# A change to a kernel

A Trainium2 kernel in raw Bass. Each change is traced through the code before it is run; then its result is given, and at the end why.

## The inputs

From the reference program:

~~~python
kernel_name = 'mk_flamingo_gated_d1_seqx_r2_9a48d0'
~~~

The reference program's inputs, by name, type and shape:

~~~text
x: float32 [16, 224, 512]
ctx_1024: float32 [16, 750, 512]
g_xattn: float32 [1]
g_ffn: float32 [1]
L0_ffn_gate_w: float32 [512, 8]
L0_ffn_w1: float32 [8, 512, 256]
L0_ffn_w2: float32 [8, 256, 512]
L0_ffn_w3: float32 [8, 512, 256]
~~~

## The kernel

This version passes the check below. Parts that the changes do not touch are left out, as marked.

~~~python
import concourse.bass as bass
from concourse import mybir
from contextlib import ExitStack
import numpy as np
F32 = mybir.dt.float32
I32 = mybir.dt.int32
U32 = mybir.dt.uint32
ALU = mybir.AluOpType
ACT = mybir.ActivationFunctionType
AX = mybir.AxisListType
B, S, D = 16, 224, 512
C = 750
E, HID, TOPK = 8, 256, 2
T = B * S
EPS = 1e-5
P = 128
TT = S // 2
CR, NC = 125, 6
KD = D // P
KH = HID // P
EB = T // P
TRASH = E * EB
NB = (T * TOPK) // P + E - 1
AHEAD = 2
NBM = NB + AHEAD
RING = 6
assert (NB - AHEAD - 1) % RING == 0
def hold(eng, sem, value):
    eng.wait_ge(sem, value)
    eng.nop(nofuse=True)
class Seq:
    def __init__(self, eng, sem, base=0):
        self.eng, self.sem, self.base, self.n = eng, sem, base, 0
    def done(self, ins):
        self.n += 1
        return ins.then_inc(self.sem, 1)
    def settle(self):
        hold(self.eng, self.sem, self.base + self.n)
def build(nc, x, ctx, g_xattn, g_ffn, gate_w, w1, w2, w3, out):
    xf_dram = nc.dram_tensor("xf_rows", (T + P, D), F32).ap()
    table = nc.dram_tensor("route_table", ((TRASH + 1) * P, 2), I32).ap()
    st = ExitStack()
    with st:
        def sb(name, shape, dt=F32):
            return st.enter_context(nc.sbuf_tensor(name, shape, dt))
        def ps(name, shape, dt=F32):
            return st.enter_context(nc.psum_tensor(name, shape, dt))
        def sem(name):
            return st.enter_context(nc.semaphore(name))
        w13 = sb("w13", [P, E * KD * 2 * HID])
        w2s = sb("w2s", [P, E * KH * D])
        gate = sb("gate", [P, KD, E])
        ident = sb("ident", [P, P])
        lower = sb("lower", [TT, TT])
        ones = sb("ones", [TT, P])
        zeros = sb("zeros", [P, D])
        iota_e = sb("iota_e", [TT, E])
        ebase = sb("ebase", [TT, E])
        tok = sb("tok", [TT, 2])
        neg_half = sb("neg_half", [TT, 4])
        euler = sb("euler", [TT, 2 * E])
        init_i = sb("init_i", [P, TRASH + 1], I32)
        init_t = sb("init_t", [P, TRASH + 1, 2], I32)
        g_raw = sb("g_raw", [P, 2])
        g_tanh = sb("g_tanh", [P, 2])
        ctx_sb = [sb(f"ctx{u}", [CR, NC, D]) for u in range(2)]
        ctxT = [sb(f"ctxT{u}", [P, KD, C]) for u in range(2)]
        x_sb = [sb(f"x{u}", [TT, 2, D]) for u in range(2)]
        xn = sb("xn", [TT, 2, D])
# ... lines 70 to 84 left out
        M = sb("M", [TT, 2, E])
        R = sb("R", [TT, 2, E])
# ... lines 87 to 103 left out
        bmap = sb("bmap", [1, 2, NBM], I32)
        meta = [sb(f"meta{n}", [P, 2], I32) for n in range(RING)]
        score = [meta[n][:, 1:2].bitcast(F32) for n in range(RING)]
        xg = [sb(f"xg{u}", [P, D]) for u in range(2)]
        xgT = [ctxT[u][:, 0, 0:KD * P] for u in range(2)]
        sg, hh, hhT = ctxT[0][:, 1, 0:HID], ctxT[1][:, 1, 0:HID], ctxT[0][:, 2, 0:KH * P]
        y_sb = [sb(f"y{u}", [P, D]) for u in range(2)]
        bank = [ps(f"bank{n}", [P, 512]) for n in range(8)]
        T_ps, H_ps, O_ps, X_ps, L_ps = bank[0:2], bank[2:4], bank[4:6], bank[6], bank[7]
        lg_ps, rk_ps = L_ps[0:TT, 0:2 * E], L_ps[0:TT, 64:64 + 2 * E]
        cnt_ps = L_ps[:, 128:128 + E]
        small_loaded = sem("small_loaded")
        consts = sem("consts")
# ... lines 117 to 119 left out
        table_ready = sem("table_ready")
        x_loaded = [sem(f"x_loaded{u}") for u in range(2)]
        ctx_loaded = [[sem(f"ctx_loaded{u}_{c}") for c in range(NC)] for u in range(2)]
        w_loaded = sem("w_loaded")
        ctxT_made, ctxT_ready = sem("ctxT_made"), sem("ctxT_ready")
        h_made, a_ready, attn_part = sem("h_made"), sem("a_ready"), sem("attn_part")
        xn_ready, xn_seen = sem("xn_ready"), sem("xn_seen")
# ... lines 127 to 137 left out
        meta_loaded = [sem(f"meta_loaded{n}") for n in range(RING)]
        gathered = [sem(f"gathered{u}") for u in range(2)]
        xgT_made, xgT_ready = sem("xgT_made"), sem("xgT_ready")
        up_made, sg_ready, hh_ready = sem("up_made"), sem("sg_ready"), sem("hh_ready")
        hhT_made, hhT_ready = sem("hhT_made"), sem("hhT_ready")
        y_made, y_ready = sem("y_made"), sem("y_ready")
        added = sem("added")
        def batches(eng, body):
            body(0, 0, 0)
            with eng.Fori(0, (B - 2) // 2) as it:
                body(it * 2 + 1, 1, it)
                body(it * 2 + 2, 0, it + 1)
            body(B - 1, 1, (B - 1) // 2)
        def blocks(eng, body):
            for b in range(AHEAD + 1):
                body(b, b, 0)
            with eng.Fori(0, (NB - AHEAD - 1) // RING) as it:
                for b in range(AHEAD + 1, AHEAD + 1 + RING):
                    body(it * RING + b, b % RING, it + b // RING)
        block = st.enter_context(nc.Block())
        @block.sync
        def _(sp):
            def load_x(i, u):
                sp.dma_start(x_sb[u][:, :, :], x[bass.ds(i * S, S), :].rearrange("(t p) d -> p t d", p=TT)).then_inc(x_loaded[u], 16)
            def load_ctx(i, u, c):
                sp.dma_start(ctx_sb[u][:, c, :], ctx[bass.ds(i * C + c * CR, CR), :]).then_inc(ctx_loaded[u][c], 16)
# ... lines 164 to 166 left out
            for n, g in enumerate((g_xattn, g_ffn)):
                sp.dma_start(g_raw[:, n:n + 1], g.rearrange("(a n) -> a n", a=1).to_broadcast([P, 1])).then_inc(small_loaded, 16)
            sp.dma_start(gate[:, :, :], gate_w.rearrange("(k p) e -> p k e", p=P)).then_inc(small_loaded, 16)
            load_x(1, 1)
            for c in range(NC):
                load_ctx(1, 1, c)
            sp.wait_ge(consts, 1)
            sp.dma_start(table.rearrange("(p n) c -> p n c", p=P), init_t[:, :, :]).then_inc(table_ready, 16)
            sp.dma_start(out[T:T + P, :], zeros[:, :]).then_inc(table_ready, 16)
            sp.dma_start(xf_dram[T:T + P, :], zeros[:, :]).then_inc(table_ready, 16)
            def load_weights(e):
                for src, at in ((w1, 0), (w3, HID)):
                    dst = w13[:, bass.ds(e * KD * 2 * HID, KD * 2 * HID)].rearrange("p (k n) -> p k n", k=KD)[:, :, at:at + HID]
                    sp.dma_start(dst, src[bass.ds(e * D, D), :].rearrange("(k p) n -> p k n", p=P)).then_inc(w_loaded, 16)
                dst = w2s[:, bass.ds(e * KH * D, KH * D)].rearrange("p (k n) -> p k n", k=KH)
                sp.dma_start(dst, w2[bass.ds(e * HID, HID), :].rearrange("(k p) n -> p k n", p=P)).then_inc(w_loaded, 16)
            def store_rows(j, v, hj):
                sp.wait_ge(x2_ready, j * 2 + 2)
                sp.dma_start(out[bass.ds(j * S, S), :].rearrange("(t p) d -> p t d", p=TT), x2[v][:, :, :]).then_inc(x2_stored[v], 16)
                sp.wait_ge(xf_ready, j * 2 + 2)
                sp.dma_start(xf_dram[bass.ds(j * S, S), :].rearrange("(t p) d -> p t d", p=TT), xf[v][:, :, :]).then_inc(xf_stored[v], 16)
            def step(i, u, h):
                first_, last = isinstance(i, int) and i == 0, isinstance(i, int) and i == B - 1
                if u == 0:
                    load_weights(h)
                if not first_:
                    sp.wait_ge(x2_ready, i * 2)
                    if not last:
                        load_x(i + 1, 1 - u)
                    store_rows(i - 1, 1 - u, None)
                if not last:
                    for c in range(NC):
                        sp.wait_ge(attn_part, i * NC + c + 1)
                        load_ctx(i + 2, u, c)
            step(0, 0, 0)
            with sp.Fori(0, (B - 4) // 2) as it:
                step(it * 2 + 1, 1, it)
                step(it * 2 + 2, 0, it + 1)
            step_tail = B - 3
            step(step_tail, 1, None)
            for i in (B - 2, B - 1):
                u = i % 2
                if u == 0:
                    load_weights(i // 2)
                sp.wait_ge(x2_ready, i * 2)
                if i < B - 1:
                    load_x(i + 1, 1 - u)
                store_rows(i - 1, 1 - u, None)
            store_rows(B - 1, 1, None)
            for v in range(2):
                sp.wait_ge(x2_stored[v], 16 * B // 2)
                sp.wait_ge(xf_stored[v], 16 * B // 2)
            sp.nop().then_inc(phase2, 1)
            sp.wait_ge(map_ready, 1)
            for v in range(2):
                sp.wait_ge(routed[v], 16 * 2 * TOPK * B // 2)
            def load_meta(b, n):
                if not (isinstance(b, int) and b < RING):
                    sp.wait_ge(added, b * 16 - (RING - 1) * 16)
                row = sp.value_load(bmap[0:1, 1, bass.ds(b, 1)], min_val=0, max_val=TRASH)
                sp.dma_start(meta[n][:, :], table[bass.ds(row * P, P), :]).then_inc(meta_loaded[n], 16)
# ... lines 228 to 232 left out
            for b in range(NBM - NBM % RING, NBM):
                load_meta(b, b % RING)
            sp.wait_ge(added, 16 * NB)
        @block.gpsimd
        def _(pool):
            seq = Seq(pool, pool_seq)
            g = nc.gpsimd
            seq.done(g.memset(ident[:, :], 0.0))
            seq.done(g.memset(lower[:, :], 1.0))
            seq.done(g.memset(ones[:, :], 1.0))
            seq.done(g.memset(zeros[:, :], 0.0))
            seq.done(g.memset(neg_half[:, :], -0.5))
            seq.done(g.memset(euler[:, :], float(np.e)))
            seq.done(g.memset(R[:, :, :], 0.0))
            seq.done(g.iota(iota_e[:, :], pattern=[[1, E]], base=0, channel_multiplier=0, allow_small_or_imprecise_dtypes=True))
            seq.done(g.iota(ebase[:, :], pattern=[[T, E]], base=0, channel_multiplier=0, allow_small_or_imprecise_dtypes=True))
            seq.done(g.iota(tok[:, :], pattern=[[TT, 2]], base=0, channel_multiplier=1, allow_small_or_imprecise_dtypes=True))
            seq.done(g.iota(bidx[:, :], pattern=[[1, NBM]], base=0, channel_multiplier=0, allow_small_or_imprecise_dtypes=True))
            seq.done(g.iota(init_i[:, :], pattern=[[1, TRASH + 1]], base=0, channel_multiplier=TRASH + 1))
            seq.done(g.memset(init_t[:, :, :], 0))
            seq.settle()
            seq.done(g.affine_select(out=ident[:, :], in_=ident[:, :], compare_op=ALU.not_equal, fill=1.0, base=0, pattern=[[-1, P]], channel_multiplier=1))
            seq.done(g.affine_select(out=lower[:, :], in_=lower[:, :], compare_op=ALU.is_gt, fill=0.0, base=0, pattern=[[1, TT]], channel_multiplier=-1))
            seq.settle()
            def inv_std(mv, at, ready, out_ready, n):
                hold(pool, ready, n)
                seq.done(g.tensor_scalar(ve[:, at:at + 2], mv[:, :, 1], EPS, None, ALU.add))
                seq.settle()
                g.tensor_tensor(rstd[:, at:at + 2], ve[:, at:at + 2], neg_half[:, at:at + 2], ALU.pow).then_inc(out_ready, 1)
            def route_batch(j, v, n):
                pool.wait_ge(dl_ready, n)
                g.tensor_tensor(ex[:, :, :].rearrange("p t e -> p (t e)"), euler[:, :], dl[:, :, :].rearrange("p t e -> p (t e)"), ALU.pow).then_inc(ex_ready, 1)
                hold(pool, route_ready, n)
                for t in range(2):
                    for k in range(TOPK):
                        m = t * TOPK + k
                        g.indirect_dma_start(out=table, out_offset=bass.IndirectOffsetOnAxis(ap=pos_i[v][:, m:m + 1], axis=0),
                                             in_=route[v][:, t, k, :], in_offset=None).then_inc(routed[v], 16)
            inv_std(mv1, 0, mv1_ready, rstd1_ready, 1)
            pool.wait_ge(table_ready, 48)
            def step(i, u, base):
                seq.base, seq.n = base, 0
                first_, last = isinstance(i, int) and i == 0, isinstance(i, int) and i == B - 1
                if not first_:
                    inv_std(mv2, 2, mv2_ready, rstd2_ready, i)
                if not last:
                    inv_std(mv1, 0, mv1_ready, rstd1_ready, i + 2)
                if not first_:
                    route_batch(i - 1, 1 - u, i)
                return seq.n
            at = seq.base + seq.n
            at += step(0, 0, at)
            PER = 2
            with pool.Fori(0, (B - 2) // 2) as it:
                assert step(it * 2 + 1, 1, it * (2 * PER) + at) == PER
                step(it * 2 + 2, 0, it * (2 * PER) + (at + PER))
            at += PER * (B - 2)
            at += step(B - 1, 1, at)
            seq.base, seq.n = at, 0
            inv_std(mv2, 2, mv2_ready, rstd2_ready, B)
            route_batch(B - 1, 1, B)
            pool.wait_ge(phase2, 1)
            for v in range(2):
                pool.wait_ge(routed[v], 16 * 2 * TOPK * B // 2)
            def gather(b, n, lap):
                hold(pool, meta_loaded[n], lap * 16 + 16)
                g.indirect_dma_start(out=xg[n % 2][:, :], out_offset=None, in_=xf_dram,
                                     in_offset=bass.IndirectOffsetOnAxis(ap=meta[n][:, 0:1], axis=0)).then_inc(gathered[n % 2], 16)
            def scatter(b, n):
                pool.wait_ge(y_ready, b + 1)
                if not (isinstance(b, int) and b == 0):
                    hold(pool, added, b * 16)
                g.indirect_dma_start(out=out, out_offset=bass.IndirectOffsetOnAxis(ap=meta[n][:, 0:1], axis=0),
                                     in_=y_sb[n % 2][:, :], in_offset=None, compute_op=ALU.add).then_inc(added, 16)
            for b in range(AHEAD):
                gather(b, b, 0)
            def step2(b, n, lap):
                pool.wait_ge(xgT_made, b + 1)
                gather(b + AHEAD, (n + AHEAD) % RING, lap + (n + AHEAD) // RING)
                if not (isinstance(b, int) and b == 0):
                    scatter(b - 1, (n - 1) % RING)
            blocks(pool, step2)
            scatter(NB - 1, (NB - 1) % RING)
            for u in range(2):
                pool.wait_ge(gathered[u], 16 * ((NBM + 1 - u) // 2))
            pool.wait_ge(added, 16 * NB)
        @block.scalar
        def _(act):
            a = nc.scalar
            act.wait_ge(small_loaded, 48)
            a.activation(g_tanh[:, :], g_raw[:, :], ACT.Tanh).then_inc(tanh_ready, 1)
            def ctxT_out(i, u, c):
                n = i * NC + c
                act.wait_ge(ctxT_made, n + 1)
                a.activation(ctxT[u][:, :, c * CR:(c + 1) * CR], T_ps[c % 2][:, 0:KD * CR].rearrange("p (k r) -> p k r", k=KD), ACT.Copy).then_inc(ctxT_ready, 1)
            def gelu(i, c):
                n = i * NC + c
                act.wait_ge(h_made, n + 1)
                if not (isinstance(i, int) and i == 0):
                    act.wait_ge(attn_part, n + 1 - NC)
                a.activation(aT[:, c, :], H_ps[c % 2][0:CR, 0:S], ACT.Gelu_apprx_tanh).then_inc(a_ready, 1)
            for c in range(NC):
                ctxT_out(0, 0, c)
            def step(i, u, h):
                last = isinstance(i, int) and i == B - 1
                for c in range(NC):
                    if not last:
                        ctxT_out(i + 1, 1 - u, c)
                    gelu(i, c)
            batches(act, step)
            def y_out(b, u):
                act.wait_ge(y_made, b + 1)
                if not (isinstance(b, int) and b < 2):
                    act.wait_ge(added, (b - 1) * 16)
                a.activation(y_sb[u][:, :], O_ps[u][:, :], ACT.Copy, scale=g_tanh[:, 1:2]).then_inc(y_ready, 1)
            def step2(b, n, lap):
                first_, u = isinstance(b, int) and b == 0, n % 2
                if not first_:
                    act.wait_ge(hhT_made, b)
                    a.activation(hhT, bank[6][:, 0:KH * P], ACT.Copy).then_inc(hhT_ready, 1)
                act.wait_ge(up_made, b + 1)
                if not first_:
                    act.wait_ge(hh_ready, b)
                a.activation(sg, H_ps[u][:, 0:HID], ACT.Silu, scale=score[n]).then_inc(sg_ready, 1)
                if not first_:
                    y_out(b - 1, 1 - u)
            blocks(act, step2)
            act.wait_ge(hhT_made, NB)
            a.activation(hhT, bank[6][:, 0:KH * P], ACT.Copy).then_inc(hhT_ready, 1)
            y_out(NB - 1, (NB - 1) % 2)
        @block.vector
        def _(dve):
            v = nc.vector
            seq = Seq(dve, dve_seq)
            dve.wait_ge(pool_seq, 15)
            seq.done(v.tensor_scalar(init_i[:, :], init_i[:, :], P - 1, None, ALU.bitwise_and))
            seq.settle()
            v.tensor_scalar(init_t[:, :, 0], init_i[:, :], float(T), None, ALU.add).then_inc(consts, 1)
            def norm_stats(src, mv, ready):
                for t in range(2):
                    seq.done(v.bn_stats(stats[:, t, :], src[:, t, :]))
                seq.settle()
                for t in range(2):
                    last = v.bn_aggr(mv[:, t, :], stats[:, t, :])
                    if t == 0:
                        seq.done(last)
                last.then_inc(ready, 1)
            def ln1(i, u, n_x, first_):
                dve.wait_ge(x_loaded[u], n_x)
                norm_stats(x_sb[u], mv1, mv1_ready)
                dve.wait_ge(mv1_ready, i + 1)
                dve.wait_ge(rstd1_ready, i + 1)
                if not first_:
                    dve.wait_ge(small_made, 2 if isinstance(i, int) and i == 1 else i * 4 - 4)
                for t in range(2):
                    v.tensor_scalar(xn[:, t, :], x_sb[u][:, t, :], mv1[:, t, 0:1], rstd[:, t:t + 1], ALU.subtract, ALU.mult).then_inc(xn_ready, 1)
            def residual_ln2(j, v_, hj, first2):
                dve.wait_ge(attn_part, j * NC + NC)
                dve.wait_ge(x2_stored[v_], hj * 16)
                for t in range(2):
                    v.scalar_tensor_tensor(x2[v_][:, t, :], O_ps[t][0:TT, :], g_tanh[0:TT, 0:1], x_sb[v_][:, t, :], ALU.mult, ALU.add).then_inc(x2_ready, 1)
                dve.wait_ge(x2_ready, j * 2 + 2)
                norm_stats(x2[v_], mv2, mv2_ready)
                dve.wait_ge(mv2_ready, j + 1)
                dve.wait_ge(rstd2_ready, j + 1)
                dve.wait_ge(xf_stored[v_], hj * 16)
                for t in range(2):
                    v.tensor_scalar(xf[v_][:, t, :], x2[v_][:, t, :], mv2[:, t, 0:1], rstd[:, 2 + t:3 + t], ALU.subtract, ALU.mult).then_inc(xf_ready, 1)
            def small_out(idx, dst):
                dve.wait_ge(small_made, idx + 1)
                v.tensor_copy(dst, X_ps[:, 0:KD * TT].rearrange("p (k r) -> p k r", k=KD)).then_inc(small_ready, 1)
# ... lines 404 to 426 left out
            def route_scores(j, v_, hj):
                dve.wait_ge(ex_ready, j + 1)
                seq.done(v.reduce_sum(sm[:, :], ex[:, :, :], AX.X))
                seq.settle()
                seq.done(v.reciprocal(rs[:, :], sm[:, :]))
                dve.wait_ge(routed[v_], hj * (16 * 2 * TOPK))
                for k in range(TOPK):
                    seq.done(v.tensor_copy(route[v_][:, :, k, 0], tok[:, :]))
                seq.settle()
                for t in range(2):
                    seq.done(v.tensor_scalar(route[v_][:, t, :, 1].bitcast(F32), ex[:, t, 0:TOPK], rs[:, t:t + 1], None, ALU.mult))
                seq.done(v.tensor_scalar(tok[:, :], tok[:, :], float(S), None, ALU.add))
            def route_pos(j, v_):
# ... lines 440 to 442 left out
                for t in range(2):
                    ins = v.tensor_tensor(pos_e[:, t, :], rk_ps[:, t * E:(t + 1) * E], ebase[:, :], ALU.add)
                    if t == 0:
                        seq.done(ins)
                ins.then_inc(pos_read, 1)
                dve.wait_ge(pos_read, j + 1)
                seq.settle()
                for k in range(TOPK):
                    seq.done(v.tensor_tensor(pos_o[:, :, k, :], pos_e[:, :, :], oh[:, :, k, :], ALU.mult))
                seq.settle()
                seq.done(v.reduce_sum(pos_f[:, :], pos_o[:, :, :, :].rearrange("p t k e -> p (t k) e"), AX.X))
                seq.settle()
                v.tensor_copy(pos_i[v_][:, :], pos_f[:, :]).then_inc(route_ready, 1)
            ln1(0, 0, 16, True)
            dve.wait_ge(tanh_ready, 1)
            for t in range(2):
                small_out(t, xnT[0][:, :, t * TT:(t + 1) * TT])
            def step(i, u, h, base):
                seq.base, seq.n = base, 0
                first_, last = isinstance(i, int) and i == 0, isinstance(i, int) and i == B - 1
                hj = h if u else h - 1
                if not first_:
                    residual_ln2(i - 1, 1 - u, hj, None)
                if not last:
                    ln1(i + 1, 1 - u, (h + 1) * 16 + 16 if u else h * 16 + 16, False)
                if not first_:
                    for t in range(2):
                        small_out(i * 4 + t, xfT[:, t, :, :])
                if not last:
                    for t in range(2):
                        small_out(i * 4 + 2 + t, xnT[1 - u][:, :, t * TT:(t + 1) * TT])
                if not first_:
                    route_top(i - 1)
                    route_scores(i - 1, 1 - u, hj)
                    route_pos(i - 1, 1 - u)
                return seq.n
            at = seq.base + seq.n
            at += step(0, 0, 0, at)
            PER = DVE_STEPS
            with dve.Fori(0, (B - 2) // 2) as it:
                got = step(it * 2 + 1, 1, it, it * (2 * PER) + at)
                assert got == PER, got
                step(it * 2 + 2, 0, it + 1, it * (2 * PER) + (at + PER))
            at += PER * (B - 2)
            at += step(B - 1, 1, (B - 1) // 2, at)
            seq.base, seq.n = at, 0
            residual_ln2(B - 1, 1, (B - 1) // 2, None)
# ... lines 490 to 493 left out
            route_pos(B - 1, 1)
            def one(ins):
                seq.done(ins)
                seq.settle()
# ... lines 498 to 514 left out
            seq.done(v.tensor_copy(bmap[:, 0, :], m_e[:, :]))
            one(v.tensor_scalar(bmap[:, 1, :], m_r[:, :], float(TRASH), None, ALU.add))
            v.engine_nop().then_inc(map_ready, 1)
            def xgT_out(b, u):
                dve.wait_ge(xgT_made, b + 1)
                v.tensor_copy(xgT[u], T_ps[u][:, :]).then_inc(xgT_ready, 1)
            xgT_out(0, 0)
            def step2(b, n, lap):
                u = n % 2
                xgT_out(b + 1, 1 - u)
                dve.wait_ge(sg_ready, b + 1)
                if not (isinstance(b, int) and b == 0):
                    dve.wait_ge(hhT_made, b)
                v.scalar_tensor_tensor(hh, H_ps[u][:, HID:2 * HID], score[n], sg, ALU.mult, ALU.mult).then_inc(hh_ready, 1)
            blocks(dve, step2)
        @block.tensor
        def _(pe):
            t_ = nc.tensor
            pe.wait_ge(pool_seq, 15)
# ... lines 534 to 573 left out
            def rank(j):
                pe.wait_ge(mask_ready, j + 1)
                t_.matmul(rk_ps, lower[:, :], M[:, :, :].rearrange("p t e -> p (t e)"), start=True, stop=False)
                t_.matmul(rk_ps, ones[:, 0:TT], R[:, :, :].rearrange("p t e -> p (t e)"), start=False, stop=True).then_inc(rank_made, 1)
# ... lines 578 to 583 left out
            def step(i, u, h):
                first_, last = isinstance(i, int) and i == 0, isinstance(i, int) and i == B - 1
                for c in range(NC):
                    if not last:
                        trans_ctx(i + 1, 1 - u, c, h * 16 + 16 if not u else h * 16 + 32, False)
                    mm1(i, u, c, first_)
                    if c >= 2:
                        mm2(i, u, c - 2, first_)
                    if c in (1, 2) and not first_:
                        pe.wait_ge(xf_ready, i * 2 - 2 + c)
                        small_trans(i * 4 + c - 1, xf[1 - u][:, c - 1, :], False)
                    if c in (3, 4) and not last:
                        pe.wait_ge(xn_ready, i * 2 + c)
                        small_trans(i * 4 + c - 1, xn[:, c - 3, :], False)
                    if c == 4 and not first_:
                        logits(i - 1)
                mm2(i, u, NC - 2, first_)
                if not first_:
                    rank(i - 1)
                mm2(i, u, NC - 1, first_)
# ... lines 604 to 608 left out
            rank(B - 1)
            pe.wait_ge(route_ready, B)
            t_.matmul(cnt_ps, ones[:, :], R[:, 0, :], start=True, stop=True).then_inc(counts_made, 1)
            pe.wait_ge(w_loaded, 16 * 3 * E)
            pe.wait_ge(map_ready, 1)
            def trans_rows(b, u, n_g, first_):
                pe.wait_ge(gathered[u], n_g)
                if not first_:
                    pe.wait_ge(xgT_ready, b - 1)
                for k in range(KD):
                    ins = t_.transpose(T_ps[u][:, k * P:(k + 1) * P], xg[u][:, k * P:(k + 1) * P], ident[:, :])
                ins.then_inc(xgT_made, 1)
            def trans_hid(b):
                pe.wait_ge(hh_ready, b + 1)
                if not (isinstance(b, int) and b == 0):
                    pe.wait_ge(hhT_ready, b)
                for k in range(KH):
                    ins = t_.transpose(bank[6][:, k * P:(k + 1) * P], hh[:, k * P:(k + 1) * P], ident[:, :])
                ins.then_inc(hhT_made, 1)
            def up(b, u, e, first2):
                pe.wait_ge(xgT_ready, b + 1)
                if not first2:
                    pe.wait_ge(hh_ready, b - 1)
                for k in range(KD):
                    ins = t_.matmul(H_ps[u][:, :], xgT[u][:, k * P:(k + 1) * P], w13[:, bass.ds(e * (KD * 2 * HID) + k * 2 * HID, 2 * HID)], start=k == 0, stop=k == KD - 1)
                ins.then_inc(up_made, 1)
            def down(b, u, e, first2):
                pe.wait_ge(hhT_ready, b + 1)
                if not first2:
                    pe.wait_ge(y_ready, b - 1)
                for k in range(KH):
                    ins = t_.matmul(O_ps[u][:, :], hhT[:, k * P:(k + 1) * P], w2s[:, bass.ds(e * (KH * D) + k * D, D)], start=k == 0, stop=k == KH - 1)
                ins.then_inc(y_made, 1)
            def expert(b):
                return pe.value_load(bmap[0:1, 0, bass.ds(b, 1)], min_val=0, max_val=E - 1)
            trans_rows(0, 0, 16, True)
            def step2(b, n, lap):
                u = n % 2
                h = lap * (RING // 2) + n // 2
                if isinstance(b, int) and b == 0:
                    trans_rows(1, 1, 16, True)
                    up(0, 0, expert(0), True)
                    return
                trans_hid(b - 1)
                trans_rows(b + 1, 1 - u, h * 16 + 32 if u else h * 16 + 16, False)
                small = isinstance(b, int)
                up(b, u, expert(b), small and b < 2)
                down(b - 1, 1 - u, expert(b - 1), small and b - 1 < 2)
            blocks(pe, step2)
            trans_hid(NB - 1)
            down(NB - 1, (NB - 1) % 2, expert(NB - 1), False)
DVE_STEPS = 30
_INS = ['x', 'ctx_1024', 'g_xattn', 'g_ffn', 'L0_ffn_gate_w', 'L0_ffn_w1', 'L0_ffn_w2', 'L0_ffn_w3']
def kernel(**inputs):
    import concourse.bacc as _bacc
# ... lines 664 to 666 left out
    for name in _INS:
# ... lines 668 to 671 left out
        args.append(nc.dram_tensor(f"in_{name}", a.shape, mybir.dt.from_np(a.dtype), kind="ExternalInput").ap())
    args.append(nc.dram_tensor("out_rows", (T + P, D), F32, kind="ExternalOutput").ap())
# ... lines 674 to 677 left out
~~~

## The check

Each version is built for the chip and then run in the instruction-level simulator with its race detector on. The run must end, and the outputs must be finite and agree with the reference within bounds. A version can fail by a data race, a semaphore race, a deadlock, NaN or inf, wrong values, a read of memory that it has not written, or a refusal by the build. The simulator fills memory that was never written with NaN and refuses most reads of bytes that still belong to an earlier tile.

## Change 1, to the kernel above

~~~diff
--- before.py
+++ after.py
@@ -3,6 +3,7 @@
 from contextlib import ExitStack
 import numpy as np
 F32 = mybir.dt.float32
+F16 = mybir.dt.float16
 I32 = mybir.dt.int32
 U32 = mybir.dt.uint32
 ALU = mybir.AluOpType
@@ -13,6 +14,12 @@
 E, HID, TOPK = 8, 256, 2
 T = B * S
 EPS = 1e-5
+X_BITS = 10
+TOP = 15
+BIAS, MANT = 127, 23
+HID_BITS = TOP - 2 * ((D - 1).bit_length() + TOP)
+PARTS = ((0, 0), (0, 1), (1, 0))
+E_MIN = BIAS - 127 + TOP
 P = 128
 TT = S // 2
 CR, NC = 125, 6
@@ -47,23 +54,32 @@
             return st.enter_context(nc.psum_tensor(name, shape, dt))
         def sem(name):
             return st.enter_context(nc.semaphore(name))
-        w13 = sb("w13", [P, E * KD * 2 * HID])
-        w2s = sb("w2s", [P, E * KH * D])
+        w13 = sb("w13", [P, E * KD * 2 * 2 * HID], F16)
+        w2s = sb("w2s", [P, E * KH * 2 * D], F16)
+        w_raw = sb("w_raw", [P, KD * HID])
+        w_max = sb("w_max", [P, 1])
+        w_gmax = sb("w_gmax", [P, 1])
+        w_exp = sb("w_exp", [P, 1], I32)
+        w_expf = sb("w_expf", [P, 1])
+        w_s = sb("w_s", [P, 1], I32)
+        w_inv = sb("w_inv", [P, 3, E], I32)
+        w1_s = sb("w1_s", [P, E])
+        q_tmp = sb("q_tmp", [P, 2, E])
+        Q = sb("Q", [P, E * 3])
+        cols = [sb(f"cols{u}", [P, 3]) for u in range(2)]
         gate = sb("gate", [P, KD, E])
         ident = sb("ident", [P, P])
         lower = sb("lower", [TT, TT])
         ones = sb("ones", [TT, P])
-        zeros = sb("zeros", [P, D])
         iota_e = sb("iota_e", [TT, E])
         ebase = sb("ebase", [TT, E])
         tok = sb("tok", [TT, 2])
         neg_half = sb("neg_half", [TT, 4])
         euler = sb("euler", [TT, 2 * E])
-        init_i = sb("init_i", [P, TRASH + 1], I32)
-        init_t = sb("init_t", [P, TRASH + 1, 2], I32)
         g_raw = sb("g_raw", [P, 2])
         g_tanh = sb("g_tanh", [P, 2])
-        ctx_sb = [sb(f"ctx{u}", [CR, NC, D]) for u in range(2)]
+        ctx_buf = [sb(f"ctx{u}", [P, NC, D]) for u in range(2)]
+        ctx_sb = [b[0:CR] for b in ctx_buf]
         ctxT = [sb(f"ctxT{u}", [P, KD, C]) for u in range(2)]
         x_sb = [sb(f"x{u}", [TT, 2, D]) for u in range(2)]
         xn = sb("xn", [TT, 2, D])
@@ -104,10 +120,14 @@
         bmap = sb("bmap", [1, 2, NBM], I32)
         meta = [sb(f"meta{n}", [P, 2], I32) for n in range(RING)]
         score = [meta[n][:, 1:2].bitcast(F32) for n in range(RING)]
-        xg = [sb(f"xg{u}", [P, D]) for u in range(2)]
-        xgT = [ctxT[u][:, 0, 0:KD * P] for u in range(2)]
-        sg, hh, hhT = ctxT[0][:, 1, 0:HID], ctxT[1][:, 1, 0:HID], ctxT[0][:, 2, 0:KH * P]
-        y_sb = [sb(f"y{u}", [P, D]) for u in range(2)]
+        zeros = ctxT[1][:, 2, 0:D]
+        init_i = ctxT[1][:, 3, 0:TRASH + 1].bitcast(I32)
+        init_t = ctxT[1][:, 0, 0:2 * (TRASH + 1)].bitcast(I32).rearrange("p (n c) -> p n c", c=2)
+        xg = [ctx_buf[u][:, 0, :] for u in range(2)]
+        y_sb = [ctx_buf[u][:, 1, :] for u in range(2)]
+        xgT = [[ctxT[u][:, 2 * k, 0:KD * P // 2].bitcast(F16) for k in range(2)] for u in range(2)]
+        sg, hh = ctxT[0][:, 1, 0:HID], ctxT[1][:, 1, 0:HID]
+        hhT = [ctxT[k][:, 3, 0:KH * P // 2].bitcast(F16) for k in range(2)]
         bank = [ps(f"bank{n}", [P, 512]) for n in range(8)]
         T_ps, H_ps, O_ps, X_ps, L_ps = bank[0:2], bank[2:4], bank[4:6], bank[6], bank[7]
         lg_ps, rk_ps = L_ps[0:TT, 0:2 * E], L_ps[0:TT, 64:64 + 2 * E]
@@ -120,7 +140,8 @@
         table_ready = sem("table_ready")
         x_loaded = [sem(f"x_loaded{u}") for u in range(2)]
         ctx_loaded = [[sem(f"ctx_loaded{u}_{c}") for c in range(NC)] for u in range(2)]
-        w_loaded = sem("w_loaded")
+        w_loaded, w_max_ready, w_gmax_ready, w_scaled = (sem(n) for n in ("w_loaded", "w_max_ready", "w_gmax_ready", "w_scaled"))
+        w_high, w_split, q_ready, cols_ready = (sem(n) for n in ("w_high", "w_split", "q_ready", "cols_ready"))
         ctxT_made, ctxT_ready = sem("ctxT_made"), sem("ctxT_ready")
         h_made, a_ready, attn_part = sem("h_made"), sem("a_ready"), sem("attn_part")
         xn_ready, xn_seen = sem("xn_ready"), sem("xn_seen")
@@ -138,6 +159,7 @@
         meta_loaded = [sem(f"meta_loaded{n}") for n in range(RING)]
         gathered = [sem(f"gathered{u}") for u in range(2)]
         xgT_made, xgT_ready = sem("xgT_made"), sem("xgT_ready")
+        xgT_high, hhT_high = sem("xgT_high"), sem("hhT_high")
         up_made, sg_ready, hh_ready = sem("up_made"), sem("sg_ready"), sem("hh_ready")
         hhT_made, hhT_ready = sem("hhT_made"), sem("hhT_ready")
         y_made, y_ready = sem("y_made"), sem("y_ready")
@@ -148,6 +170,20 @@
                 body(it * 2 + 1, 1, it)
                 body(it * 2 + 2, 0, it + 1)
             body(B - 1, 1, (B - 1) // 2)
+        def weight_at(kind, e, part):
+            if kind == 2:
+                return w2s[:, bass.ds(e * (KH * 2 * D), KH * 2 * D)].rearrange("p (k h n) -> p k h n", k=KH, h=2)[:, :, part, :]
+            return w13[:, bass.ds(e * (KD * 4 * HID), KD * 4 * HID)].rearrange("p (k h n) -> p k h n", k=KD, h=2)[:, :, part, kind * HID:(kind + 1) * HID]
+        def weight_turns(body):
+            def turn(i, u, h):
+                if isinstance(i, int) and i == 0:
+                    body(0, 2, E - 1)
+                elif u:
+                    body(h * 3 + 1, 0, h)
+                    body(h * 3 + 2, 1, h)
+                else:
+                    body(h * 3, 2, h - 1)
+            return turn
         def blocks(eng, body):
             for b in range(AHEAD + 1):
                 body(b, b, 0)
@@ -172,14 +208,14 @@
                 load_ctx(1, 1, c)
             sp.wait_ge(consts, 1)
             sp.dma_start(table.rearrange("(p n) c -> p n c", p=P), init_t[:, :, :]).then_inc(table_ready, 16)
-            sp.dma_start(out[T:T + P, :], zeros[:, :]).then_inc(table_ready, 16)
-            sp.dma_start(xf_dram[T:T + P, :], zeros[:, :]).then_inc(table_ready, 16)
-            def load_weights(e):
-                for src, at in ((w1, 0), (w3, HID)):
-                    dst = w13[:, bass.ds(e * KD * 2 * HID, KD * 2 * HID)].rearrange("p (k n) -> p k n", k=KD)[:, :, at:at + HID]
-                    sp.dma_start(dst, src[bass.ds(e * D, D), :].rearrange("(k p) n -> p k n", p=P)).then_inc(w_loaded, 16)
-                dst = w2s[:, bass.ds(e * KH * D, KH * D)].rearrange("p (k n) -> p k n", k=KH)
-                sp.dma_start(dst, w2[bass.ds(e * HID, HID), :].rearrange("(k p) n -> p k n", p=P)).then_inc(w_loaded, 16)
+            sp.dma_start(out[T:T + P, :], zeros).then_inc(table_ready, 16)
+            sp.dma_start(xf_dram[T:T + P, :], zeros).then_inc(table_ready, 16)
+            def load_weight(n, kind, e):
+                if not (isinstance(n, int) and n == 0):
+                    sp.wait_ge(w_split, n)
+                src, rows, k = ((w1, D, KD), (w3, D, KD), (w2, HID, KH))[kind]
+                sp.dma_start(w_raw[:, :].rearrange("p (k n) -> p k n", k=k), src[bass.ds(e * rows, rows), :].rearrange("(k p) n -> p k n", p=P)).then_inc(w_loaded, 16)
+            weights_of_batch = weight_turns(load_weight)
             def store_rows(j, v, hj):
                 sp.wait_ge(x2_ready, j * 2 + 2)
                 sp.dma_start(out[bass.ds(j * S, S), :].rearrange("(t p) d -> p t d", p=TT), x2[v][:, :, :]).then_inc(x2_stored[v], 16)
@@ -187,8 +223,7 @@
                 sp.dma_start(xf_dram[bass.ds(j * S, S), :].rearrange("(t p) d -> p t d", p=TT), xf[v][:, :, :]).then_inc(xf_stored[v], 16)
             def step(i, u, h):
                 first_, last = isinstance(i, int) and i == 0, isinstance(i, int) and i == B - 1
-                if u == 0:
-                    load_weights(h)
+                weights_of_batch(i, u, h)
                 if not first_:
                     sp.wait_ge(x2_ready, i * 2)
                     if not last:
@@ -203,11 +238,10 @@
                 step(it * 2 + 1, 1, it)
                 step(it * 2 + 2, 0, it + 1)
             step_tail = B - 3
-            step(step_tail, 1, None)
+            step(step_tail, 1, step_tail // 2)
             for i in (B - 2, B - 1):
                 u = i % 2
-                if u == 0:
-                    load_weights(i // 2)
+                weights_of_batch(i, u, i // 2)
                 sp.wait_ge(x2_ready, i * 2)
                 if i < B - 1:
                     load_x(i + 1, 1 - u)
@@ -240,7 +274,7 @@
             seq.done(g.memset(ident[:, :], 0.0))
             seq.done(g.memset(lower[:, :], 1.0))
             seq.done(g.memset(ones[:, :], 1.0))
-            seq.done(g.memset(zeros[:, :], 0.0))
+            seq.done(g.memset(zeros, 0.0))
             seq.done(g.memset(neg_half[:, :], -0.5))
             seq.done(g.memset(euler[:, :], float(np.e)))
             seq.done(g.memset(R[:, :, :], 0.0))
@@ -248,7 +282,7 @@
             seq.done(g.iota(ebase[:, :], pattern=[[T, E]], base=0, channel_multiplier=0, allow_small_or_imprecise_dtypes=True))
             seq.done(g.iota(tok[:, :], pattern=[[TT, 2]], base=0, channel_multiplier=1, allow_small_or_imprecise_dtypes=True))
             seq.done(g.iota(bidx[:, :], pattern=[[1, NBM]], base=0, channel_multiplier=0, allow_small_or_imprecise_dtypes=True))
-            seq.done(g.iota(init_i[:, :], pattern=[[1, TRASH + 1]], base=0, channel_multiplier=TRASH + 1))
+            seq.done(g.iota(init_i, pattern=[[1, TRASH + 1]], base=0, channel_multiplier=TRASH + 1))
             seq.done(g.memset(init_t[:, :, :], 0))
             seq.settle()
             seq.done(g.affine_select(out=ident[:, :], in_=ident[:, :], compare_op=ALU.not_equal, fill=1.0, base=0, pattern=[[-1, P]], channel_multiplier=1))
@@ -268,9 +302,13 @@
                         m = t * TOPK + k
                         g.indirect_dma_start(out=table, out_offset=bass.IndirectOffsetOnAxis(ap=pos_i[v][:, m:m + 1], axis=0),
                                              in_=route[v][:, t, k, :], in_offset=None).then_inc(routed[v], 16)
+            def weight_max(n, kind, e):
+                hold(pool, w_max_ready, n + 1)
+                g.partition_all_reduce(w_gmax[:, :], w_max[:, :], P, bass.bass_isa.ReduceOp.max).then_inc(w_gmax_ready, 1)
+            weights_of_batch = weight_turns(weight_max)
             inv_std(mv1, 0, mv1_ready, rstd1_ready, 1)
             pool.wait_ge(table_ready, 48)
-            def step(i, u, base):
+            def step(i, u, h, base):
                 seq.base, seq.n = base, 0
                 first_, last = isinstance(i, int) and i == 0, isinstance(i, int) and i == B - 1
                 if not first_:
@@ -279,15 +317,16 @@
                     inv_std(mv1, 0, mv1_ready, rstd1_ready, i + 2)
                 if not first_:
                     route_batch(i - 1, 1 - u, i)
+                weights_of_batch(i, u, h)
                 return seq.n
             at = seq.base + seq.n
-            at += step(0, 0, at)
+            at += step(0, 0, 0, at)
             PER = 2
             with pool.Fori(0, (B - 2) // 2) as it:
-                assert step(it * 2 + 1, 1, it * (2 * PER) + at) == PER
-                step(it * 2 + 2, 0, it * (2 * PER) + (at + PER))
+                assert step(it * 2 + 1, 1, it, it * (2 * PER) + at) == PER
+                step(it * 2 + 2, 0, it + 1, it * (2 * PER) + (at + PER))
             at += PER * (B - 2)
-            at += step(B - 1, 1, at)
+            at += step(B - 1, 1, (B - 1) // 2, at)
             seq.base, seq.n = at, 0
             inv_std(mv2, 2, mv2_ready, rstd2_ready, B)
             route_batch(B - 1, 1, B)
@@ -296,14 +335,14 @@
                 pool.wait_ge(routed[v], 16 * 2 * TOPK * B // 2)
             def gather(b, n, lap):
                 hold(pool, meta_loaded[n], lap * 16 + 16)
-                g.indirect_dma_start(out=xg[n % 2][:, :], out_offset=None, in_=xf_dram,
+                g.indirect_dma_start(out=xg[n % 2], out_offset=None, in_=xf_dram,
                                      in_offset=bass.IndirectOffsetOnAxis(ap=meta[n][:, 0:1], axis=0)).then_inc(gathered[n % 2], 16)
             def scatter(b, n):
                 pool.wait_ge(y_ready, b + 1)
                 if not (isinstance(b, int) and b == 0):
                     hold(pool, added, b * 16)
                 g.indirect_dma_start(out=out, out_offset=bass.IndirectOffsetOnAxis(ap=meta[n][:, 0:1], axis=0),
-                                     in_=y_sb[n % 2][:, :], in_offset=None, compute_op=ALU.add).then_inc(added, 16)
+                                     in_=y_sb[n % 2], in_offset=None, compute_op=ALU.add).then_inc(added, 16)
             for b in range(AHEAD):
                 gather(b, b, 0)
             def step2(b, n, lap):
@@ -331,43 +370,57 @@
                 if not (isinstance(i, int) and i == 0):
                     act.wait_ge(attn_part, n + 1 - NC)
                 a.activation(aT[:, c, :], H_ps[c % 2][0:CR, 0:S], ACT.Gelu_apprx_tanh).then_inc(a_ready, 1)
+            def weight_high(n, kind, e):
+                hold(act, w_scaled, n + 1)
+                k = (KD, KD, KH)[kind]
+                a.activation(weight_at(kind, e, 0), w_raw[:, :].rearrange("p (k n) -> p k n", k=k), ACT.Copy, scale=w_s[:, :].bitcast(F32)).then_inc(w_high, 1)
+            weights_of_batch = weight_turns(weight_high)
             for c in range(NC):
                 ctxT_out(0, 0, c)
+            act.wait_ge(table_ready, 48)
             def step(i, u, h):
                 last = isinstance(i, int) and i == B - 1
                 for c in range(NC):
                     if not last:
                         ctxT_out(i + 1, 1 - u, c)
                     gelu(i, c)
+                weights_of_batch(i, u, h)
             batches(act, step)
+            def rows_high(b, u):
+                act.wait_ge(xgT_made, b + 1)
+                a.activation(xgT[u][0], T_ps[u][:, :], ACT.Copy, scale=2.0 ** X_BITS).then_inc(xgT_high, 1)
+            def hid_high(b):
+                act.wait_ge(hhT_made, b + 1)
+                a.activation(hhT[0], bank[6][:, 0:KH * P], ACT.Copy).then_inc(hhT_high, 1)
+            rows_high(0, 0)
             def y_out(b, u):
                 act.wait_ge(y_made, b + 1)
                 if not (isinstance(b, int) and b < 2):
                     act.wait_ge(added, (b - 1) * 16)
-                a.activation(y_sb[u][:, :], O_ps[u][:, :], ACT.Copy, scale=g_tanh[:, 1:2]).then_inc(y_ready, 1)
+                a.activation(y_sb[u], O_ps[u][:, :], ACT.Copy, scale=cols[u][:, 1:2]).then_inc(y_ready, 1)
             def step2(b, n, lap):
                 first_, u = isinstance(b, int) and b == 0, n % 2
                 if not first_:
-                    act.wait_ge(hhT_made, b)
-                    a.activation(hhT, bank[6][:, 0:KH * P], ACT.Copy).then_inc(hhT_ready, 1)
+                    hid_high(b - 1)
+                rows_high(b + 1, 1 - u)
+                act.wait_ge(cols_ready, b + 1)
                 act.wait_ge(up_made, b + 1)
                 if not first_:
                     act.wait_ge(hh_ready, b)
-                a.activation(sg, H_ps[u][:, 0:HID], ACT.Silu, scale=score[n]).then_inc(sg_ready, 1)
+                a.activation(sg, H_ps[u][:, 0:HID], ACT.Silu, scale=cols[u][:, 0:1]).then_inc(sg_ready, 1)
                 if not first_:
                     y_out(b - 1, 1 - u)
             blocks(act, step2)
-            act.wait_ge(hhT_made, NB)
-            a.activation(hhT, bank[6][:, 0:KH * P], ACT.Copy).then_inc(hhT_ready, 1)
+            hid_high(NB - 1)
             y_out(NB - 1, (NB - 1) % 2)
         @block.vector
         def _(dve):
             v = nc.vector
             seq = Seq(dve, dve_seq)
             dve.wait_ge(pool_seq, 15)
-            seq.done(v.tensor_scalar(init_i[:, :], init_i[:, :], P - 1, None, ALU.bitwise_and))
+            seq.done(v.tensor_scalar(init_i, init_i, P - 1, None, ALU.bitwise_and))
             seq.settle()
-            v.tensor_scalar(init_t[:, :, 0], init_i[:, :], float(T), None, ALU.add).then_inc(consts, 1)
+            v.tensor_scalar(init_t[:, :, 0], init_i, float(T), None, ALU.add).then_inc(consts, 1)
             def norm_stats(src, mv, ready):
                 for t in range(2):
                     seq.done(v.bn_stats(stats[:, t, :], src[:, t, :]))
@@ -453,6 +506,23 @@
                 seq.done(v.reduce_sum(pos_f[:, :], pos_o[:, :, :, :].rearrange("p t k e -> p (t k) e"), AX.X))
                 seq.settle()
                 v.tensor_copy(pos_i[v_][:, :], pos_f[:, :]).then_inc(route_ready, 1)
+            def weight_scale(n, kind, e):
+                dve.wait_ge(w_loaded, n * 16 + 16)
+                v.tensor_reduce(w_max[:, :], w_raw[:, :], AX.X, ALU.max, apply_absolute_value=True).then_inc(w_max_ready, 1)
+                dve.wait_ge(w_gmax_ready, n + 1)
+                seq.done(v.tensor_scalar(w_exp[:, :], w_gmax[:, :].bitcast(I32), MANT, None, ALU.logical_shift_right))
+                seq.settle()
+                seq.done(v.tensor_scalar(w_expf[:, :], w_exp[:, :], float(E_MIN), float(1 << MANT), ALU.max, ALU.mult))
+                seq.settle()
+                seq.done(v.tensor_scalar(w_inv[:, kind, bass.ds(e, 1)], w_expf[:, :], float((TOP - 1) << MANT), None, ALU.subtract))
+                v.tensor_scalar(w_s[:, :], w_expf[:, :], -1.0, float((2 * BIAS + TOP - 1) << MANT), ALU.mult, ALU.add).then_inc(w_scaled, 1)
+                dve.wait_ge(w_scaled, n + 1)
+                if kind == 0:
+                    seq.done(v.tensor_copy(w1_s[:, bass.ds(e, 1)], w_s[:, :].bitcast(F32)))
+                dve.wait_ge(w_high, n + 1)
+                part = [weight_at(kind, e, h) for h in range(2)]
+                v.scalar_tensor_tensor(part[1], w_raw[:, :].rearrange("p (k n) -> p k n", k=(KD, KD, KH)[kind]), w_s[:, :].bitcast(F32), part[0], ALU.mult, ALU.subtract).then_inc(w_split, 1)
+            weights_of_batch = weight_turns(weight_scale)
             ln1(0, 0, 16, True)
             dve.wait_ge(tanh_ready, 1)
             for t in range(2):
@@ -475,15 +545,16 @@
                     route_top(i - 1)
                     route_scores(i - 1, 1 - u, hj)
                     route_pos(i - 1, 1 - u)
+                weights_of_batch(i, u, h)
                 return seq.n
             at = seq.base + seq.n
             at += step(0, 0, 0, at)
             PER = DVE_STEPS
             with dve.Fori(0, (B - 2) // 2) as it:
-                got = step(it * 2 + 1, 1, it, it * (2 * PER) + at)
-                assert got == PER, got
-                step(it * 2 + 2, 0, it + 1, it * (2 * PER) + (at + PER))
-            at += PER * (B - 2)
+                got = step(it * 2 + 1, 1, it, it * PER + at)
+                got2 = step(it * 2 + 2, 0, it + 1, it * PER + (at + got))
+                assert got + got2 == PER, (got, got2)
+            at += PER * (B - 2) // 2
             at += step(B - 1, 1, (B - 1) // 2, at)
             seq.base, seq.n = at, 0
             residual_ln2(B - 1, 1, (B - 1) // 2, None)
@@ -515,18 +586,38 @@
             seq.done(v.tensor_copy(bmap[:, 0, :], m_e[:, :]))
             one(v.tensor_scalar(bmap[:, 1, :], m_r[:, :], float(TRASH), None, ALU.add))
             v.engine_nop().then_inc(map_ready, 1)
-            def xgT_out(b, u):
-                dve.wait_ge(xgT_made, b + 1)
-                v.tensor_copy(xgT[u], T_ps[u][:, :]).then_inc(xgT_ready, 1)
-            xgT_out(0, 0)
+            inv = w_inv[:, :, :].bitcast(F32)
+            Qe = Q[:, :].rearrange("p (e c) -> p e c", c=3)
+            seq.done(v.tensor_scalar(Qe[:, :, 0], inv[:, 0, :], 2.0 ** -X_BITS, None, ALU.mult))
+            seq.done(v.tensor_scalar(Qe[:, :, 2], w1_s[:, :], 2.0 ** (HID_BITS - X_BITS), None, ALU.mult))
+            one(v.scalar_tensor_tensor(q_tmp[:, 0, :], inv[:, 0, :], 2.0 ** -HID_BITS, inv[:, 1, :], ALU.mult, ALU.mult))
+            one(v.tensor_tensor(q_tmp[:, 1, :], q_tmp[:, 0, :], inv[:, 2, :], ALU.mult))
+            one(v.tensor_scalar(Qe[:, :, 1], q_tmp[:, 1, :], g_tanh[:, 1:2], None, ALU.mult))
+            def rows_low(b, u):
+                dve.wait_ge(xgT_high, b + 1)
+                v.scalar_tensor_tensor(xgT[u][1], T_ps[u][:, :], 2.0 ** X_BITS, xgT[u][0], ALU.mult, ALU.subtract).then_inc(xgT_ready, 1)
+            def hid_low(b):
+                dve.wait_ge(hhT_high, b + 1)
+                v.tensor_tensor(hhT[1], bank[6][:, 0:KH * P], hhT[0], ALU.subtract).then_inc(hhT_ready, 1)
+            rows_low(0, 0)
             def step2(b, n, lap):
-                u = n % 2
-                xgT_out(b + 1, 1 - u)
+                u, first_ = n % 2, isinstance(b, int) and b == 0
+                if not (isinstance(b, int) and b < 2):
+                    dve.wait_ge(y_ready, b - 1)
+                dve.wait_ge(meta_loaded[n], lap * 16 + 16)
+                e = dve.value_load(bmap[0:1, 0, bass.ds(b, 1)], min_val=0, max_val=E - 1)
+                v.tensor_scalar(cols[u][:, 0:2], Q[:, bass.ds(e * 3, 2)], score[n], None, ALU.mult)
+                v.tensor_copy(cols[u][:, 2:3], Q[:, bass.ds(e * 3 + 2, 1)]).then_inc(cols_ready, 1)
+                if not first_:
+                    hid_low(b - 1)
+                rows_low(b + 1, 1 - u)
+                dve.wait_ge(cols_ready, b + 1)
                 dve.wait_ge(sg_ready, b + 1)
-                if not (isinstance(b, int) and b == 0):
+                if not first_:
                     dve.wait_ge(hhT_made, b)
-                v.scalar_tensor_tensor(hh, H_ps[u][:, HID:2 * HID], score[n], sg, ALU.mult, ALU.mult).then_inc(hh_ready, 1)
+                v.scalar_tensor_tensor(hh, H_ps[u][:, HID:2 * HID], cols[u][:, 2:3], sg, ALU.mult, ALU.mult).then_inc(hh_ready, 1)
             blocks(dve, step2)
+            hid_low(NB - 1)
         @block.tensor
         def _(pe):
             t_ = nc.tensor
@@ -609,7 +700,7 @@
             rank(B - 1)
             pe.wait_ge(route_ready, B)
             t_.matmul(cnt_ps, ones[:, :], R[:, 0, :], start=True, stop=True).then_inc(counts_made, 1)
-            pe.wait_ge(w_loaded, 16 * 3 * E)
+            pe.wait_ge(w_split, 3 * E)
             pe.wait_ge(map_ready, 1)
             def trans_rows(b, u, n_g, first_):
                 pe.wait_ge(gathered[u], n_g)
@@ -629,15 +720,18 @@
                 pe.wait_ge(xgT_ready, b + 1)
                 if not first2:
                     pe.wait_ge(hh_ready, b - 1)
-                for k in range(KD):
-                    ins = t_.matmul(H_ps[u][:, :], xgT[u][:, k * P:(k + 1) * P], w13[:, bass.ds(e * (KD * 2 * HID) + k * 2 * HID, 2 * HID)], start=k == 0, stop=k == KD - 1)
+                for m, (k, part) in enumerate((k, part) for k in range(KD) for part in PARTS):
+                    rows = xgT[u][part[0]][:, k * P:(k + 1) * P]
+                    w = w13[:, bass.ds(e * (KD * 4 * HID) + (2 * k + part[1]) * 2 * HID, 2 * HID)]
+                    ins = t_.matmul(H_ps[u][:, :], rows, w, start=m == 0, stop=m == KD * len(PARTS) - 1)
                 ins.then_inc(up_made, 1)
             def down(b, u, e, first2):
                 pe.wait_ge(hhT_ready, b + 1)
                 if not first2:
                     pe.wait_ge(y_ready, b - 1)
-                for k in range(KH):
-                    ins = t_.matmul(O_ps[u][:, :], hhT[:, k * P:(k + 1) * P], w2s[:, bass.ds(e * (KH * D) + k * D, D)], start=k == 0, stop=k == KH - 1)
+                for m, (k, part) in enumerate((k, part) for k in range(KH) for part in PARTS):
+                    rows = hhT[part[0]][:, k * P:(k + 1) * P]
+                    ins = t_.matmul(O_ps[u][:, :], rows, w2s[:, bass.ds(e * (KH * 2 * D) + (2 * k + part[1]) * D, D)], start=m == 0, stop=m == KH * len(PARTS) - 1)
                 ins.then_inc(y_made, 1)
             def expert(b):
                 return pe.value_load(bmap[0:1, 0, bass.ds(b, 1)], min_val=0, max_val=E - 1)
@@ -657,7 +751,7 @@
             blocks(pe, step2)
             trans_hid(NB - 1)
             down(NB - 1, (NB - 1) % 2, expert(NB - 1), False)
-DVE_STEPS = 30
+DVE_STEPS = 70
 _INS = ['x', 'ctx_1024', 'g_xattn', 'g_ffn', 'L0_ffn_gate_w', 'L0_ffn_w1', 'L0_ffn_w2', 'L0_ffn_w3']
 def kernel(**inputs):
     import concourse.bacc as _bacc
~~~

### Trace

1. Hunks in order.
- Constants: `X_BITS`=10, `TOP`=15, `HID_BITS`=15−2·(9+15)=−33, `E_MIN`=15, `PARTS` with three products.
- `w13`, `w2s` become F16 high and low parts; new `w_raw`, scale tiles, `Q`, `cols`; `ctx_buf` gets 128 partitions.
- `zeros`, `init_i`, `init_t` become views of `ctxT`, as `xgT`, `hhT` already were; `xg`, `y_sb` become views of `ctx_buf`.
- New semaphores `w_*`, `cols_ready`, `xgT_high`, `hhT_high`; `weight_at`, `weight_turns`.
- SP: `load_weight` into `w_raw`. Pool: `weight_max`. ACT: `weight_high`, `wait_ge(table_ready, 48)`, `rows_high`, `hid_high`. DVE: `weight_scale`, `Q`, `rows_low`, `hid_low`, `cols`. PE: waits on `w_split`, 12 and 6 matmuls. `DVE_STEPS`=70.

2. SBUF bytes per partition. Weights are unchanged: `w13` 8·4·4·256·2=65536, `w2s` 32768. Removed: `zeros` 2048, `init_i` 900 and `init_t` 1800 (TRASH+1=225), `xg` 4096, `y_sb` 4096, together 12940. Added: `w_raw` 4096 and under 500 of small tiles. The total shrinks.

3. Weight turns. i=0 gives (n=0, kind 2, e=7). Odd i gives n=3h+1 and 3h+2 for expert h. Even i gives n=3h, kind 2, e=h−1: i=2 is (3,2,0), i=14 is (21,2,6). i=15, h=7, gives 22 and 23. That is 24 turns, each (kind, e) once, equal to `wait_ge(w_split, 3 * E)`. On SP the loop covers i=1..12, `step(13, 1, 6)` gives 19 and 20, the tail 21 to 23. All four engines use the same order.

4. `dve_seq` count. Each `weight_scale` has three `seq.done`, four for kind 0. An odd step has 30+4+3=37, an even step 30+3=33, sum 70. `PER * (B - 2) // 2` is 490 for seven trips. The assert holds.

5. Can the weight chain deadlock? SP waits `w_split >= n` at the head of step i, which DVE meets at the end of step i−1. That DVE step needs `attn_part` of batch i−2 and x(i), loaded in SP step i−1. In an odd step SP blocks on the second load until DVE has split the first, at the end of DVE step i, before `load_x(i+1)`, `store_rows(i-1)` and `load_ctx(i+2)`.
- DVE step i, odd, calls `ln1(i + 1, 1 - u, ...)`, which waits on `x_loaded`. At i=1, h=0: `ln1(2, 0, (0+1)*16+16 = 32)` needs two loads on `x_loaded[0]`, x(0) and x(2).
- x(0) can come from the prologue (lines 164 to 166 are left out). SP step 0 is `first_` and loads no x. `load_x(i + 1, 1 - u)` at SP step 1 is `load_x(2, 0)`, so the previous line must be corrected: DVE step i needs x(i+1), loaded in SP step i.

6. SP step 1 in program order: `weights_of_batch(1, 1, 0)` runs `load_weight(1, 0, 0)` with `wait_ge(w_split, 1)`, then `load_weight(2, 1, 0)` with `wait_ge(w_split, 2)`, and only then `wait_ge(x2_ready, 2)` and `load_x(2, 0)`.
- `w_split` reaches 1 from `weight_scale(0)` at the end of DVE step 0. It reaches 2 from `weight_scale(1)`, the `weights_of_batch` call at the end of DVE step 1.
- DVE step 1 runs `residual_ln2(0)`, then `ln1(2, 0, 32)`, whose first line is `dve.wait_ge(x_loaded[u], n_x)`.
- Is the 32 met without SP step 1? The passing count says x(2) is the second load on slot 0, and `x_sb[0]` still holds x(0) until `residual_ln2(0)` has read it, which is why SP waits on `x2_ready >= 2` first. The printed `load_x` calls are `load_x(1, 1)` and those inside the steps. `x_loaded[0]` stands at 16.
- The cycle: SP waits `w_split >= 2`; that increment lies behind `ln1(2)` in the DVE stream; `ln1(2)` waits `x_loaded[0] >= 32`; that DMA lies behind the SP wait. No other engine increments either semaphore. The passing `load_weights` had no wait, so this edge is new. The cycle holds on every schedule.

7. Does something fail before that point? Among the instructions that run earlier are the prologue and turn 0.
- `zeros` is `ctxT[1][:, 2, 0:512]`, `init_i` row 3 columns 0:225, `init_t` row 0 columns 0:450; all inside C=750 and disjoint. Pool writes them, settles, DVE waits `pool_seq >= 15`, SP waits `consts`.
- The first ACT write to `ctxT[1]` is `ctxT_out(1, 1, 0)` in step 0, after `act.wait_ge(table_ready, 48)`, the full count of the three DMAs that read those views. `ctxT_out(0, 0, c)` touches only `ctxT[0]`. That wait closes the overlap.
- Turn 0: `w_loaded >= 16`, reduce, `w_max_ready`, Pool `partition_all_reduce`, `w_gmax_ready`, two settles, `w_scaled`, ACT high part, `w_high`, DVE low part, `w_split`. Each read has a wait on its writer.
- Turn 0 placement: ACT runs `weight_high(0)` after gelu of batch 0; Pool runs `weight_max(0)` after `inv_std(mv1, …, 2)`, met by `ln1(1)` in DVE step 0. SP step 0 issues the load first. This turn completes.
- `w_loaded`: load 1 is issued only after `w_split >= 1`, so one DMA is in flight at a time and 16 and 32 are unambiguous.
- `w_exp` rewrite in turn 1 is never reached.

8. Operand legality at build. Matmul operands are both F16 with an fp32 PSUM output of 512 columns, one bank. `rows_low` and `hid_low` take one PSUM input each; the Trainium skill, "PSUM — Partial Sum Buffer", allows a VectorE instruction at most one. F16 writes go to SBUF only. All operands start at partition 0. `w_raw` as [128, 4, 256] or [128, 2, 512] matches `weight_at` for each kind. `xgT` is 256 fp32 columns viewed as 512 F16; `hhT` 128 viewed as 256. On `partition_all_reduce` with a [128, 1] operand, `apply_absolute_value` and `value_load` on DVE the Trainium skill does not say whether the build accepts them; that stays open.

9. Phase two, briefly. `tensor_scalar(cols[u][:, 0:2], …)` carries no increment, and `cols_ready` sits on the following `tensor_copy`; ACT reads `cols[u][:, 0:1]` on that count. `meta[n]` is now read by DVE before `cols_ready`, which precedes `sg_ready` and so `added`. `q_ready` is unused; the last `one(...)` settles `Q`. At b=1, `cols[1]` is a first write; at b≥2 `y_ready >= b-1` frees the slot. The one doubtful edge here is the uncounted write, a possible race report, and it lies far after step 1.

10. Weighing. The cycle of step 6 is certain and closes at i=1, using only printed lines: `sp.wait_ge(w_split, n)` with n=2 against `dve.wait_ge(x_loaded[0], 32)`. A build refusal on one of the open operands of step 8 would come earlier but is only possible. The `cols` edge is never reached. The expected result is a hang in batch step 1, with SP and DVE waiting on each other.

Verdict before the run: it deadlocks (chance of passing: 2 in 100).

### Result

The version deadlocked.

~~~text
DeadlockException: Deadlock detected!
simulate(): machine quiescent with 16 timeline(s) still parked — deadlock:
  Core 0: DVE waits for SP, SP waits for DVE.
  The program has branches, so an instruction said to be still to come may never run.
  Core 0: DVE is stuck at I-1559 (BNStats, kernel.py:426): x_loaded0 (Sem106) is 16 and must be >= 32. SP I-122 (DMACopy, kernel.py:197) would add 16, but comes 3 instructions after I-106, where SP is stuck; 1 more instruction would add to it.
  Core 0: SP is stuck at I-106 (DMACopy, kernel.py:217): w_split (Sem125) is 1 and must be >= 2. DVE I-1719 (TensorScalarPtr, kernel.py:524) would add 1, but comes 85 instructions 
~~~

## Trying a fix

Step 6 found this cycle. The message's DVE line gives x_loaded0 at 16, short of 32; its SP line gives w_split at 1, short of 2. A repair must issue the x, store and context DMAs before a weight load waits on the current DVE step.

~~~diff
--- before.py
+++ after.py
@@ -224,5 +224,4 @@
             def step(i, u, h):
                 first_, last = isinstance(i, int) and i == 0, isinstance(i, int) and i == B - 1
-                weights_of_batch(i, u, h)
                 if not first_:
                     sp.wait_ge(x2_ready, i * 2)
@@ -234,4 +233,5 @@
                         sp.wait_ge(attn_part, i * NC + c + 1)
                         load_ctx(i + 2, u, c)
+                weights_of_batch(i, u, h)
             step(0, 0, 0)
             with sp.Fori(0, (B - 4) // 2) as it:
@@ -242,9 +242,9 @@
             for i in (B - 2, B - 1):
                 u = i % 2
-                weights_of_batch(i, u, i // 2)
                 sp.wait_ge(x2_ready, i * 2)
                 if i < B - 1:
                     load_x(i + 1, 1 - u)
                 store_rows(i - 1, 1 - u, None)
+                weights_of_batch(i, u, i // 2)
             store_rows(B - 1, 1, None)
             for v in range(2):
~~~

SP now supplies x(i+1) before its weight waits, so DVE step i can reach its turns. The attn_part waits ahead of the weight loads need PE step i, likely independent of those turns. All 24 loads keep their order and no count or space changes. The remaining risk is a fault hidden behind batch 1, in the left-out lines or in phase two's shared views and fp16 ranges, which the first run never reached. Chance of passing: 83 in 100.

The patched version passed the check.

The run confirms that the reordered SP stream ends within bounds in the simulator; the patched version was not run on a chip. The patch cures the fault. "A repair must issue the x, store and context DMAs" asks too much: of these, DVE step i needs x(i+1) alone. By the printed code, moving the second odd-step load behind `load_x` would do; that was not run. The patch also puts every weight load behind stores or context loads that it does not need. The moves in even steps and in the tail hunks are not needed for this cycle: an even step's one load waits on a turn of the DVE step before it, and DVE step 15 waits for no x.

## Why change 1 failed

The rule comes from the code: each stream runs in program order, so a wait blocks everything behind it, including a DMA that another stream needs before it can raise the awaited semaphore. Before the change `load_weights` stood at the head of the even steps only and had no wait, so `load_x` was never held up by a wait on the weights.

A chip would hang too (not run): the Trainium skill, "Debugging Trainium Hangs", names an unsatisfiable set of semaphore waits as a usual cause of a hang.

The trace in hindsight. Step 6 decided it. Step 5 first said DVE needs "x(i), loaded in SP step i−1"; that was said of DVE step i−1 and is true. It is the same rule as the later line that DVE step i needs x(i+1), loaded in SP step i, so the remark that the line "must be corrected" was mistaken. Step 2 gave "under 500 of small tiles" correctly: 332 bytes. The source of the first load on `x_loaded[0]` rested on left-out lines; the message confirms the count. The first run settles step 8: the build accepted `partition_all_reduce`, `apply_absolute_value` and the DVE `value_load`. The uncounted `cols[u][:, 0:2]` write of step 9 also stands in the patched version, where the detector raised nothing; that settles nothing about the chip.

To carry over. When a change adds a wait to a stream, check whether the engine that raises the semaphore needs, before that increment, directly or through another engine, anything that the stream issues only after the new wait.
